# A change to a kernel

A Trainium2 kernel in raw Bass. Each change is traced through the code before it is run; then its result is given, and at the end why.

## The inputs

From the reference program:

~~~python
kernel_name = 'mk_xattn_ffn_d1_seqx_r2_d04c1f'
~~~

The reference program's inputs, by name, type and shape:

~~~text
x: float32 [8, 512, 512]
ctx_1024: float32 [8, 77, 512]
mask_BxSxS2_bk1: bool [8, 512, 77]
L0_xattn_W_merge: float32 [512, 512]
L0_xattn_b_merge: float32 [512]
L0_ffn_sim_matrix: float32 [512, 16]
L0_ffn_gates: float32 [16]
L0_ffn_q_proj: float32 [16, 512, 64]
L0_ffn_k_proj: float32 [16, 512, 64]
L0_ffn_v_proj: float32 [16, 512, 64]
L0_ffn_o_proj: float32 [16, 64, 512]
~~~

## The kernel

This version passes the check below. Parts that the changes do not touch are left out, as marked.

~~~python
from contextlib import ExitStack
import concourse.bass as bass
from concourse import mybir
ALU = mybir.AluOpType
ACT = mybir.ActivationFunctionType
AX = mybir.AxisListType
F32 = mybir.dt.float32
F32R = mybir.dt.float32r
U8 = mybir.dt.uint8
P = 128
NEG_INF = -1.0e9
CAUSAL_FILL = -1.0e30
LN_EPS = 1e-5
NORM_FLOOR = 1e-12
HEAD_SCALE = 0.125
# ... lines 16 to 23 left out
PROJECT_AT = {13: (0, 0), 15: (0, 1), 17: (1, 0), 18: (1, 1), 21: (2, 0), 23: (2, 1), 25: (3, 0), 26: (3, 1)}
STATS_SLOT, NORM_SLOT, H_T_SLOT, LOGITS_SLOT = 0, 1, 3, 4
LOGITS_T_SLOT = 5
class Seq:
    def __init__(self):
        self.base, self.k, self.static = 0, 0, 0
    def step(self):
        self.k += 1
        return self.base + self.k
# ... lines 33 to 40 left out
    def leave(self, per, turns):
        assert self.k == per, (self.k, per)
        self.base = self.static = self.first + per * turns
        self.k = 0
def products(a, b):
    return ((a[0], b[0]), (a[0], b[1]), (a[1], b[0]))
def cross_attention_then_experts_kernel(nc, x, ctx_in, mask, merge_t, bias, sim, gates, w_qkv, w_o, out):
    B, S, D = x.shape
    C = ctx_in.shape[1]
    E = sim.shape[1]
    DH = w_qkv.shape[2] // E // 3
    TILES = S // P
    KC = D // P
    Q3 = 3 * DH
    PAIRS = E // 2
    SLOTS = TILES * PAIRS
    OC = E * DH // P
    HALF = OC // 2
    CP = C + 1
    CE = CP + CP % 2
    assert TILES == 4 and KC == 4 and PAIRS == 8 and DH == 64 and SLOTS == 32 and B == 8
    W_COLS = w_qkv.shape[1] * w_qkv.shape[2]
    W_PIECE = W_COLS // B
    REV_TOP = float(E)
    x2_dram = nc.dram_tensor("x2_scratch", (B, S, D), F32, kind="Internal").ap()
    whole = ExitStack()
    with whole:
# ... lines 68 to 72 left out
            def sem(name):
                return stack.enter_context(nc.semaphore(name))
# ... lines 75 to 77 left out
        sb, _, sem, pair = alloc(whole)
        Wqkv = pair("Wqkv", [P, W_COLS])
        simn = pair("simn", [P, KC, E])
        ident = sb("ident", [P, P])
        ident_r = sb("ident_r", [P, P], F32R)
        causal_r = sb("causal_r", [P, P], F32R)
        rev = sb("rev", [P, E])
        neg_sig = sb("neg_sig", [P, E])
        neg_half = sb("neg_half", [P, TILES])
        const_ready = sem("const_ready")
        first = ExitStack()
        with first:
            sb, ps, sem, pair = alloc(first)
            X = [sb(f"X{p}", [P, TILES, D]) for p in range(2)]
            XR = [sb(f"XR{p}", [P, TILES, D]) for p in range(2)]
            CTX = [sb(f"CTX{p}", [C, D]) for p in range(2)]
            ctx = [pair(f"ctx{p}", [CP, D]) for p in range(2)]
            MASK = [sb(f"MASK{p}", [P, TILES, C], U8) for p in range(2)]
            ctx_centred = sb("ctx_centred", [C, D])
            ctxT = pair("ctxT", [P, KC, CE])
            xT = [pair(f"xT{p}", [P, S]) for p in range(2)]
            scoresT = sb("scoresT", [CE, S])
            keep = sb("keep", [P, TILES, C])
            fill = sb("fill", [P, TILES, C])
            scores = sb("scores", [P, TILES, C])
            E_un = sb("E_un", [P, TILES, C])
            att_f = sb("att_f", [P, TILES, CE])
            att = pair("att", [P, TILES, CE])
            G = pair("G", [CP, D])
            mergeT = pair("mergeT", [P, KC, D])
            stage = sb("stage", [P, W_PIECE])
            sim_f = sb("sim_f", [P, KC, E])
            sim_sq = sb("sim_sq", [P, KC, E])
            sim_ss = sb("sim_ss", [P, E])
            sim_rn = sb("sim_rn", [P, E])
            half_e = sb("half_e", [P, E])
            ones_f = sb("ones_f", [P, P])
            gate_e = sb("gate_e", [P, E])
            bias_f = sb("bias_f", [1, D])
            bias_p = pair("bias_p", [1, D])
            causal_f = sb("causal_f", [P, P])
# ... lines 119 to 122 left out
            ctx_mean = sb("ctx_mean", [C, 2])
            neg_max = sb("neg_max", [P, TILES])
            row_sum = sb("row_sum", [P, TILES])
# ... lines 126 to 128 left out
            psST = ps("psST")
            psS = ps("psS")
            psG = ps("psG")
            psX2 = [ps(f"psX2{p}") for p in range(2)]
            psCT_v = psCT[:, 0:KC * CE].rearrange("p (c k) -> p c k", c=KC)
            psS_v = psS[:, 0:TILES * CE].rearrange("p (t k) -> p t k", t=TILES)
            ld_x = [sem(f"ld_x{p}") for p in range(2)]
            ld_ctx = [sem(f"ld_ctx{p}") for p in range(2)]
            ld_mask = [sem(f"ld_mask{p}") for p in range(2)]
            ld_w = sem("ld_w")
            ld_merge = sem("ld_merge")
            ld_sim = sem("ld_sim")
            ld_gates = sem("ld_gates")
            ld_bias = sem("ld_bias")
            st_x2 = [sem(f"st_x2{p}") for p in range(2)]
            bias_placed = sem("bias_placed")
            pool_init = sem("pool_init")
            dve_init = sem("dve_init")
            act_init = sem("act_init")
            sim_normed = sem("sim_normed")
            sim_summed = sem("sim_summed")
            merge_hi = sem("merge_hi")
            merge_lo = sem("merge_lo")
            w_hi = sem("w_hi")
            w_lo = sem("w_lo")
# ... lines 154 to 159 stand in the diff
            xT_moved = sem("xT_moved")
            xT_hi = sem("xT_hi")
            xT_lo = sem("xT_lo")
            xT_used = sem("xT_used")
            scoresT_out = sem("scoresT_out")
            scores_moved = sem("scores_moved")
            scores_read = sem("scores_read")
            mask_ready = sem("mask_ready")
            var_ready = sem("var_ready")
            scale_ready = sem("scale_ready")
            max_ready = sem("max_ready")
            exp_done = sem("exp_done")
            inv_ready = sem("inv_ready")
            att_scaled = sem("att_scaled")
            att_hi = sem("att_hi")
            att_lo = sem("att_lo")
            G_summed = sem("G_summed")
            G_hi = sem("G_hi")
            G_lo = sem("G_lo")
            resid_kept = sem("resid_kept")
            x2_summed = sem("x2_summed")
# ... lines 181 to 200 stand in the diff
                @block.sync
                def _(sp):
                    def tiles_of(dram, i):
                        return dram[bass.ds(i, 1)].rearrange("b (t p) d -> p (b t) d", p=P)
                    sp.dma_start(CTX[0][:], ctx_in[0]).then_inc(ld_ctx[0], 16)
                    sp.dma_start(X[0][:], tiles_of(x, 0)).then_inc(ld_x[0], 16)
                    sp.dma_start(sim_f[:], sim.rearrange("(c p) e -> p c e", p=P)).then_inc(ld_sim, 16)
                    sp.dma_start(MASK[0][:], tiles_of(mask, 0)).then_inc(ld_mask[0], 16)
                    sp.dma_start(gate_e[:], gates.partition_broadcast(P)).then_inc(ld_gates, 16)
                    sp.dma_start(bias_f[:], bias).then_inc(ld_bias, 16)
                    sp.dma_start(CTX[1][:], ctx_in[1]).then_inc(ld_ctx[1], 16)
                    sp.dma_start(X[1][:], tiles_of(x, 1)).then_inc(ld_x[1], 16)
                    sp.dma_start(MASK[1][:], tiles_of(mask, 1)).then_inc(ld_mask[1], 16)
# ... lines 214 to 246 stand in the diff
                @block.gpsimd
                def _(pool):
                    pool.memset(neg_half[:], -0.5).then_inc(pool_init, 1)
                    pool.memset(half_e[:], -0.5).then_inc(pool_init, 1)
                    pool.memset(ones_f[:], 1.0).then_inc(pool_init, 1)
                    pool.wait_ge(pool_init, 3)
                    pool.affine_select(out=ident[:], in_=ones_f[:], compare_op=ALU.is_equal, fill=0.0, base=0,
                                       pattern=[[-1, P]], channel_multiplier=1).then_inc(pool_init, 1)
                    pool.memset(causal_f[:], 0.0).then_inc(pool_init, 1)
                    pool.wait_ge(pool_init, 5)
                    pool.affine_select(out=causal_f[:], in_=causal_f[:], compare_op=ALU.is_ge, fill=CAUSAL_FILL,
                                       base=0, pattern=[[-1, P]], channel_multiplier=1).then_inc(pool_init, 1)
                    pool.iota(rev[:], pattern=[[-1, E]], base=E, channel_multiplier=0,
                              allow_small_or_imprecise_dtypes=True).then_inc(pool_init, 1)
                    def power(m, p):
                        pool.wait_ge(var_ready, m + 1)
                        pool.tensor_tensor(row_scale[p][:], var_in[:], neg_half[:], ALU.pow).then_inc(scale_ready, 1)
# ... lines 264 to 302 stand in the diff
                            act.wait_ge(xT_used, KC * i + c - 1)
                        act.activation(xT[c % 2][0][:], psXT[c % 2][:], ACT.Copy).then_inc(xT_hi, 1)
                    def split_ahead(m):
                        act.wait_ge(ctxT_moved, m + 1)
                        if from_batch(m, 1):
                            act.wait_ge(xT_used, KC * m)
# ... lines 309 to 315 stand in the diff
                                act.activation(E_un[:, t, :], scores[:, t, :], ACT.Exp, bias=neg_max[:, t:t + 1],
                                               accum_out=row_sum[:, t:t + 1]).then_inc(exp_done, 1)
                        if score:
                            split_x(i, 2)
                        if back:
                            act.wait_ge(inv_ready, i)
                            if from_batch(i, 2):
                                act.wait_ge(att_lo, i - 1)
                                act.wait_ge(G_summed, i - 1)
                            for t in range(TILES):
                                last = act.activation(att_f[:, t, 0:C], E_un[:, t, :], ACT.Copy,
                                                      scale=row_inv[:, t:t + 1])
                            last.then_inc(att_scaled, 1)
                            act.wait_ge(att_scaled, i)
# ... lines 330 to 367 stand in the diff
                    own = Seq()
                    def link(ins):
                        ins.then_inc(dve_own, 1)
# ... lines 371 to 384 stand in the diff
                        dve.drain()
                        for t in range(TILES):
                            last = dve.bn_aggr(mv[:, t, :], stats[:, t, :])
                        link(last)
                        if from_batch(m, 1):
                            dve.wait_ge(scale_ready, m)
                        dve.tensor_scalar(var_in[:], mv[:, :, 1], LN_EPS, float(D), ALU.add, ALU.mult
                                          ).then_inc(var_ready, 1)
                    def split_x(i, c):
                        dve.wait_ge(xT_hi, KC * i + c + 1)
                        lo(xT[c % 2][1][:], psXT[c % 2][:], xT[c % 2][0][:], xT_lo)
                    def split_ahead(m):
                        dve.wait_ge(ctxT_hi, m + 1)
                        lo(ctxT[1][:, :, 0:C], psCT_v[:, :, 0:C], ctxT[0][:, :, 0:C], ctxT_lo)
                        split_x(m, 0)
                        split_x(m, 1)
                    def mask_scores(i, p):
                        dve.wait_ge(scores_moved, i + 1)
                        dve.wait_ge(scale_ready, i + 1)
                        dve.wait_ge(mask_ready, i + 1)
                        if from_batch(i, 1):
                            dve.wait_ge(exp_done, TILES * i)
                        for t in range(TILES):
                            last = dve.scalar_tensor_tensor(
                                out=scores[:, t, :], in0=psS_v[:, t, 0:C], scalar=row_scale[p][:, t:t + 1],
                                in1=keep[:, t, :], op0=ALU.mult, op1=ALU.mult)
                        last.then_inc(scores_read, 1)
# ... lines 412 to 433 stand in the diff
                        if score:
# ... lines 435 to 470 stand in the diff
                        pe.wait_ge(centred, m + 1)
                        if from_batch(m, 1):
                            pe.wait_ge(ctxT_lo, m)
                        for c in range(KC):
                            last = pe.transpose(psCT_v[:, c, 0:C], ctx_centred[:, c * P:(c + 1) * P],
                                                ident[0:C, 0:C])
                        last.then_inc(ctxT_moved, 1)
                    def move_x(m, p, c):
                        if c == 0:
                            pe.wait_ge(ld_x[p], 16 * turns(m, p))
                        if from_batch(m, 1) or c >= 2:
                            pe.wait_ge(xT_lo, KC * m + c - 1)
                        for t in range(TILES):
                            last = pe.transpose(psXT[c % 2][:, t * P:(t + 1) * P], X[p][:, t, c * P:(c + 1) * P],
                                                ident[:])
                        last.then_inc(xT_moved, 1)
                    def sum_scores(i, c):
                        pe.wait_ge(xT_lo, KC * i + c + 1)
                        if c == 0:
# ... lines 490 to 511 stand in the diff
                            pe.wait_ge(att_lo, i)
# ... lines 513 to 520 stand in the diff
                                                     start=(t == 0 and n == 0), stop=(t == TILES - 1 and n == 2))
                            last.then_inc(G_summed, 1)
                        if score:
                            pe.wait_ge(scoresT_out, i + 1)
                            if from_batch(i, 1):
                                pe.wait_ge(scores_read, i)
                            for t in range(TILES):
                                last = pe.transpose(psS_v[:, t, 0:C], scoresT[0:C, t * P:(t + 1) * P],
# ... lines 529 to 554 stand in the diff
def experts_block(nc, whole, alloc, x2_dram, w_o, out, Wqkv, simn, ident, ident_r, causal_r, rev, neg_sig,
                  neg_half, const_ready, sizes):
    B, S, D, E, DH, TILES, KC, Q3, PAIRS, SLOTS, OC, HALF = sizes
    N_TILES = B * TILES
    PW = 2 * Q3
    GK = 32 + E
    sb, ps, sem, pair = alloc(whole)
    Wo = pair("Wo", [P, OC, D])
    X2 = sb("X2", [P, D])
    H = sb("H", [P, D])
    hT = [pair(f"hT{p}", [P, D]) for p in range(2)]
# ... lines 566 to 577 left out
    resid = [sb(f"resid{p}", [P, D]) for p in range(2)]
    RW = [sb(f"RW{p}", [P, E]) for p in range(2)]
    RW_all = sb("RW_all", [P, N_TILES * E])
# ... lines 581 to 589 left out
    logit = sb("logit", [P, E])
    rank = sb("rank", [P, E])
    pick1 = sb("pick1", [P, E])
    picks = sb("picks", [P, E])
    other = sb("other", [P, E])
    active = sb("active", [P, E])
# ... lines 596 to 633 left out
    LOOP = B - 3
    def bodies(eng, body, seqs):
# ... lines 636 to 643 left out
        body(B - 1, True, True, False)
        body(B, False, True, False)
    def job_lists(k, b, qkv, attn, last_prep):
        j, g = divmod(k, PAIRS)
        prepare = qkv and (last_prep or j < TILES - 1)
        return j, g, prepare
# ... lines 650 to 660 left out
    with nc.Block() as block:
        @block.sync
        def _(sp):
            sp.dma_start(X2[:], x2_dram[0, 0:P, :]).then_inc(x2_in, 16)
# ... lines 665 to 668 left out
            def row(dram, b, t):
                return dram.rearrange("b (t p) d -> (b t) p d", p=P)[bass.ds(TILES * b + t, 1)].rearrange(
# ... lines 671 to 674 left out
            def load_resid(b, i):
                if not isinstance(b, int) or TILES * (b - 1) + i >= 2:
                    sp.wait_ge(y_out[i % 2], 16 * (2 * (b - 1) + i // 2))
                sp.dma_start(resid[i % 2][:], row(x2_dram, b - 1, i)).then_inc(res_in[i % 2], 16)
            def body(b, qkv, attn, prep):
                for j in range(TILES):
                    if qkv and (prep or j < TILES - 1):
                        sp.wait_ge(h_ready, TILES * b + j + 1)
                        sp.dma_start(X2[:], row(x2_dram, b, j + 1)).then_inc(x2_in, 16)
# ... lines 684 to 701 left out
        def _(pool):
            def powers(t, p):
                pool.wait_ge(pow_asked, t + 1)
                pool.tensor_tensor(pow_out[p][:], pow_in[:], neg_half[:, 0:2], ALU.pow).then_inc(pow_done, 1)
            def keep_gates(t, p):
                pool.wait_ge(rw_ready, t + 1)
                pool.tensor_copy(RW_all[:, bass.ds(t * E, E)], RW[p][:]).then_inc(rw_kept, 1)
# ... lines 709 to 716 left out
            for sign, base in (None, None), (1, 0), (-1, DH - 1):
                for p in range(2):
                    for row in (0, 32):
                        rows = probs[p][row:row + E, :].rearrange("k (c m) -> k c m", m=P)
# ... lines 721 to 733 left out
            def body(b, qkv, attn, prep):
                for k in range(SLOTS):
                    j, g, prepare = job_lists(k, b, qkv, attn, prep)
# ... lines 737 to 739 left out
                    if not attn and k % WO_EVERY == 0:
                        n = k // WO_EVERY
                        pool.wait_ge(wo_hi, n + 1)
                        pool.tensor_tensor(Wo[1][:, n, :], mixed_f[n % 2][:].rearrange("p a l -> p (a l)"),
                                           Wo[0][:, n, :].bitcast(F32), ALU.subtract).then_inc(wo_lo, 1)
                    if attn and k in GATES_AT:
# ... lines 746 to 752 left out
                        pool.tensor_tensor(twice, rw, inv, ALU.mult).then_inc(gates_divided, 1)
                    if attn and k in MIX_AT:
# ... lines 755 to 757 left out
                        pool.tensor_tensor(mixedT[1][:, pair_of, :], mixed_f[u % 2][:],
                                           mixedT[0][:, pair_of, :].bitcast(F32), ALU.subtract).then_inc(mix_lo, 1)
# ... lines 760 to 763 left out
        def _(act):
            moves = Seq()
            def copy_h(t, p):
                if not isinstance(t, int) or t >= 2:
                    act.wait_ge(qkv_summed, PAIRS * (t - 1))
                act.wait_ge(moved, moves.step())
                act.activation(hT[p][0][:], psT[moves.bank()][:], ACT.Copy).then_inc(moved_hi, 1)
            def gate(t):
                act.wait_ge(gate_in_ready, t + 1)
                act.activation(gate_exp[:], gate_in[:], ACT.Exp).then_inc(gate_exp_ready, 1)
            def copy_logits():
                act.wait_ge(moved, moves.step())
                act.activation(logitT[0:E, :], psT[moves.bank()][0:E, 0:P], ACT.Copy).then_inc(moved_hi, 1)
# ... lines 777 to 780 left out
            def body(b, qkv, attn, prep):
                for k in range(SLOTS):
                    j, g, prepare = job_lists(k, b, qkv, attn, prep)
# ... lines 784 to 791 left out
                    if attn and k in PROBS_T_AT:
# ... lines 793 to 797 left out
                        act.activation(keys_of(probsT[i // 2][0], i),
                                       psT[moves.bank()][:, 0:(i + 1) * P].rearrange("p (s l) -> p s l", l=P),
                                       ACT.Copy).then_inc(moved_hi, 1)
                    i = tile_copies(k, qkv, attn)
                    if i is not None:
# ... lines 803 to 809 left out
                        act.activation(qkT[0][:, :, i * P:(i + 1) * P], src, ACT.Copy).then_inc(moved_hi, 1)
                        act.activation(V[0][:, i, :, :], v_twice(i), ACT.Copy).then_inc(v_hi, 1)
# ... lines 812 to 817 left out
                    if attn and k in MIX_AT:
                        h, u = MIX_AT[k]
                        act.wait_ge(moved_lo, moves.step())
# ... lines 821 to 824 left out
                        act.activation(mixedT[0][:, 2 * u:2 * u + 2, :], mixed_f[u % 2][:], ACT.Copy).then_inc(mix_hi, 1)
                    if prepare and g == LOGITS_SLOT:
                        copy_logits()
                    if attn and k in SCORES_AT:
# ... lines 829 to 832 left out
                        act.activation(probs[i % 2][:, 0:(i + 1) * P], psM[:, 0:(i + 1) * P], ACT.Exp,
                                       bias=neg_mx[i % 2][:, 1:2], scale=HEAD_SCALE,
                                       accum_out=p_sum[i % 2][:]).then_inc(exp_done, 1)
                    if attn and k in VALUES_AT:
                        h = VALUES_AT[k]
                        act.wait_ge(valued, 2 * (b - 1) + h + 1)
                        act.activation(attT[h][:], psM[:, 0:2 * P], ACT.Copy).then_inc(attT_out, 1)
# ... lines 840 to 843 left out
        def _(dve):
            own, moves, his = Seq(), Seq(), Seq()
            def link(ins):
                ins.then_inc(own2, 1)
                dve.wait_ge(own2, own.step())
            def lo(dst, cols, dst_hi, view=None):
                moves.step()
                bank = psT[moves.bank()]
                src = bank[:, cols] if view is None else view(bank)
                dve.wait_ge(moved_hi, his.step())
                dve.tensor_tensor(dst, src, dst_hi.bitcast(F32), ALU.subtract).then_inc(moved_lo, 1)
            def row_stats(t):
                dve.wait_ge(x2_in, 16 * (t + 1))
                dve.bn_stats(stats[:], X2[:])
                dve.drain()
                link(dve.bn_aggr(mv[:], stats[:]))
                link(dve.tensor_scalar(pow_tmp[:, 0:1], mv[:, 1:2], LN_EPS, None, ALU.add))
                link(dve.reciprocal(pow_tmp[:, 1:2], pow_tmp[:, 0:1]))
                link(dve.scalar_tensor_tensor(out=pow_tmp[:, 1:2], in0=mv[:, 1:2], scalar=float(D),
                                              in1=pow_tmp[:, 1:2], op0=ALU.mult, op1=ALU.mult))
                dve.tensor_copy(pow_in[:, 0:1], pow_tmp[:, 0:1])
                dve.tensor_scalar(pow_in[:, 1:2], pow_tmp[:, 1:2], NORM_FLOOR ** 2, None, ALU.max
                                  ).then_inc(pow_asked, 1)
# ... lines 867 to 913 left out
            def body(b, qkv, attn, prep):
                for k in range(SLOTS):
                    j, g, prepare = job_lists(k, b, qkv, attn, prep)
# ... lines 917 to 999 left out
        def _(pe):
# ... lines 1001 to 1028 left out
            def body(b, qkv, attn, prep):
# ... lines 1030 to 1032 left out
                for k in range(SLOTS):
                    j, g, prepare = job_lists(k, b, qkv, attn, prep)
# ... lines 1035 to 1123 left out
                    if attn and k in PROJECT_AT:
                        i, part = PROJECT_AT[k]
# ... lines 1126 to 1138 left out
def kernel(x, ctx_1024, mask_BxSxS2_bk1, L0_xattn_W_merge, L0_xattn_b_merge, L0_ffn_sim_matrix, L0_ffn_gates,
# ... lines 1140 to 1144 left out
    E, D, DH = L0_ffn_q_proj.shape
# ... lines 1146 to 1172 left out
~~~

## The check

Each version is built for the chip and then run in the instruction-level simulator with its race detector on. The run must end, and the outputs must be finite and agree with the reference within bounds. A version can fail by a data race, a semaphore race, a deadlock, NaN or inf, wrong values, a read of memory that it has not written, or a refusal by the build. The simulator fills memory that was never written with NaN and refuses most reads of bytes that still belong to an earlier tile.

## Change 1, to the kernel above

~~~diff
--- before.py
+++ after.py
@@ -154,6 +154,7 @@
             ctx_hi = sem("ctx_hi")
             ctx_lo = sem("ctx_lo")
             centred = sem("centred")
+            ctx_summed = sem("ctx_summed")
             ctxT_moved = sem("ctxT_moved")
             ctxT_hi = sem("ctxT_hi")
             ctxT_lo = sem("ctxT_lo")
@@ -181,20 +182,22 @@
             x2_added = sem("x2_added")
             dve_own = sem("dve_own")
             def steps(eng, step, own=None, per=0):
-                step(0, 0, True, True, False)
-                step(1, 1, True, True, True)
+                step(0, 0, True, True, False, False)
+                step(1, 1, True, True, True, False)
                 with eng.Fori(0, (B - 4) // 2) as n:
                     if own:
                         own.enter(n, per)
                     for p in range(2):
-                        step(2 * n + 2 + p, p, True, True, True)
+                        step(2 * n + 2 + p, p, True, True, True, True)
                     if own:
                         own.leave(per, (B - 4) // 2)
-                step(B - 2, 0, True, True, True)
-                step(B - 1, 1, True, False, True)
-                step(B, 0, False, False, True)
+                step(B - 2, 0, True, True, True, True)
+                step(B - 1, 1, True, False, True, True)
+                step(B, 0, False, False, True, True)
+                step(B + 1, 1, False, False, False, True)
             def turns(i, p):
                 return i // 2 + 1 if isinstance(i, int) else (i - p) // 2 + 1
+            FREE = 2
             def from_batch(i, least):
                 return not isinstance(i, int) or i >= least
             with nc.Block() as block:
@@ -214,33 +217,32 @@
                     sp.dma_start(XR[1][:].rearrange("p t d -> p (t d)"), merge_t).then_inc(ld_merge, 16)
                     sp.wait_ge(act_init, 1)
                     sp.dma_start(G[0][C:CP, :].bitcast(F32), bias_p[0][:].bitcast(F32)).then_inc(bias_placed, 16)
-                    sp.wait_ge(dve_init, 1)
+                    sp.wait_ge(dve_init, 2)
                     sp.dma_start(G[1][C:CP, :].bitcast(F32), bias_p[1][:].bitcast(F32)).then_inc(bias_placed, 16)
                     w_flat = w_qkv.rearrange("p c n -> p (c n)")
-                    def step(i, p, score, ahead, back):
-                        j = i - 1
+                    def step(i, p, score, ahead, back, tail):
                         if score:
                             if from_batch(i, 1):
                                 sp.wait_ge(w_hi, i)
                                 sp.wait_ge(w_lo, i)
                             sp.dma_start(stage[:], w_flat[:, bass.ds(i * W_PIECE, W_PIECE)]).then_inc(ld_w, 16)
+                        if tail:
+                            for h in range(2):
+                                sp.wait_ge(x2_added, FREE + TILES * (i - 2) + 2 * h + 2)
+                                dst = x2_dram.rearrange("b (h t p) d -> (b h) p t d", p=P, h=2)
+                                sp.dma_start(dst[bass.ds(2 * (i - 2) + h, 1)].rearrange("a p t d -> p (a t) d"),
+                                             XR[p][:, 2 * h:2 * h + 2, :]).then_inc(st_x2[p], 16)
                         if ahead and not (isinstance(i, int) and i + 2 >= B):
-                            sp.wait_ge(centred, i + 1)
-                            sp.wait_ge(ctx_lo, i + 1)
-                            sp.dma_start(CTX[p][:], ctx_in[bass.ds(i + 2, 1)].rearrange("b c d -> (b c) d")
-                                         ).then_inc(ld_ctx[p], 16)
                             sp.wait_ge(xT_moved, KC * (i + 1))
                             sp.wait_ge(resid_kept, i + 1)
                             sp.wait_ge(var_ready, i + 1)
+                            sp.wait_ge(mask_ready, i + 1)
+                            sp.wait_ge(centred, i + 1)
+                            sp.wait_ge(ctx_lo, i + 1)
                             sp.dma_start(X[p][:], tiles_of(x, i + 2)).then_inc(ld_x[p], 16)
-                            sp.wait_ge(mask_ready, i + 1)
                             sp.dma_start(MASK[p][:], tiles_of(mask, i + 2)).then_inc(ld_mask[p], 16)
-                        if back:
-                            for h in range(2):
-                                sp.wait_ge(x2_added, TILES * j + 2 * h + 2)
-                                dst = x2_dram.rearrange("b (h t p) d -> (b h) p t d", p=P, h=2)
-                                sp.dma_start(dst[bass.ds(2 * j + h, 1)].rearrange("a p t d -> p (a t) d"),
-                                             XR[1 - p][:, 2 * h:2 * h + 2, :]).then_inc(st_x2[1 - p], 16)
+                            sp.dma_start(CTX[p][:], ctx_in[bass.ds(i + 2, 1)].rearrange("b c d -> (b c) d")
+                                         ).then_inc(ld_ctx[p], 16)
                     steps(sp, step)
                     for p in range(2):
                         sp.wait_ge(st_x2[p], 16 * B)
@@ -264,39 +266,32 @@
                     def masks(i, p):
                         pool.tensor_scalar(keep[:], MASK[p][:], -1.0, 1.0, ALU.mult, ALU.add)
                         pool.tensor_scalar(fill[:], MASK[p][:], NEG_INF, None, ALU.mult).then_inc(mask_ready, 1)
-                    def step(i, p, score, ahead, back):
+                    def step(i, p, score, ahead, back, tail):
+                        if score:
+                            pool.wait_ge(ld_mask[p], 16 * turns(i, p))
                         if back:
                             pool.wait_ge(att_hi, i)
                             pool.tensor_tensor(att[1][:], att_f[:], att[0][:].bitcast(F32), ALU.subtract
                                                ).then_inc(att_lo, 1)
                         if score:
-                            pool.wait_ge(ld_mask[p], 16 * turns(i, p))
-                            pool.wait_ge(ctx_hi, i + 1)
-                            if from_batch(i, 1):
-                                pool.wait_ge(max_ready, i)
-                            pool.tensor_tensor(ctx[p][1][0:C, :], CTX[p][:], ctx[p][0][0:C, :].bitcast(F32),
-                                               ALU.subtract).then_inc(ctx_lo, 1)
                             masks(i, p)
-                        if ahead:
-                            power(i + 1, 1 - p)
-                        if score:
                             pool.wait_ge(w_hi, i + 1)
                             dst = bass.ds(i * W_PIECE, W_PIECE)
                             pool.tensor_tensor(Wqkv[1][:, dst], stage[:], Wqkv[0][:, dst].bitcast(F32),
                                                ALU.subtract).then_inc(w_lo, 1)
+                        if ahead:
+                            power(i + 1, 1 - p)
+                        if score:
+                            pool.wait_ge(ctx_hi, i + 1)
+                            pool.tensor_tensor(ctx[p][1][0:C, :], CTX[p][:], ctx[p][0][0:C, :].bitcast(F32),
+                                               ALU.subtract).then_inc(ctx_lo, 1)
+                        if isinstance(i, int) and i == 0:
+                            pool.wait_ge(sim_summed, 2)
+                            pool.tensor_tensor(sim_rn[:], sim_ss[:], half_e[:], ALU.pow).then_inc(sim_normed, 1)
                     power(0, 0)
-                    pool.wait_ge(sim_summed, 2)
-                    pool.tensor_tensor(sim_rn[:], sim_ss[:], half_e[:], ALU.pow).then_inc(sim_normed, 1)
                     steps(pool, step)
                 @block.scalar
                 def _(act):
-                    act.wait_ge(ld_bias, 16)
-                    act.activation(bias_p[0][:], bias_f[:], ACT.Copy).then_inc(act_init, 1)
-                    act.wait_ge(ld_gates, 16)
-                    act.activation(gate_e[:], gate_e[:], ACT.Exp, scale=-1.0).then_inc(act_init, 1)
-                    act.wait_ge(pool_init, 6)
-                    act.activation(ident_r[:], ident[:], ACT.Copy).then_inc(const_ready, 1)
-                    act.activation(causal_r[:], causal_f[:], ACT.Copy).then_inc(const_ready, 1)
                     def split_x(i, c):
                         act.wait_ge(xT_moved, KC * i + c + 1)
                         if from_batch(i, 1) or c >= 2:
@@ -309,7 +304,16 @@
                         act.activation(ctxT[0][:, :, 0:C], psCT_v[:, :, 0:C], ACT.Copy).then_inc(ctxT_hi, 1)
                         split_x(m, 0)
                         split_x(m, 1)
-                    def step(i, p, score, ahead, back):
+                    def centre(m, p):
+                        act.wait_ge(ld_ctx[p], 16 * turns(m, p))
+                        if from_batch(m, 1):
+                            act.wait_ge(ctxT_moved, m)
+                        act.activation(ctx_centred[:], CTX[p][:], ACT.Copy, scale=-1.0 / D, accum_out=ctx_mean[:, 0:1]
+                                       ).then_inc(ctx_summed, 1)
+                        act.wait_ge(ctx_summed, m + 1)
+                        act.activation(ctx_centred[:], CTX[p][:], ACT.Identity, bias=ctx_mean[:, 0:1]
+                                       ).then_inc(centred, 1)
+                    def step(i, p, score, ahead, back, tail):
                         if back:
                             act.wait_ge(max_ready, i)
                             for t in range(TILES):
@@ -330,38 +334,51 @@
                             act.activation(att[0][:], att_f[:], ACT.Copy).then_inc(att_hi, 1)
                         if score:
                             split_x(i, 3)
-                            act.wait_ge(ld_ctx[p], 16 * turns(i, p))
-                            if from_batch(i, 2):
-                                act.wait_ge(x2_summed, TILES * (i - 1))
-                            else:
-                                act.wait_ge(dve_init, 2)
-                            act.activation(ctx[p][0][0:C, :], CTX[p][:], ACT.Copy).then_inc(ctx_hi, 1)
+                        if ahead:
+                            centre(i + 1, 1 - p)
+                        if score:
                             act.wait_ge(xT_used, KC * (i + 1))
                             if from_batch(i, 1):
                                 act.wait_ge(scores_moved, i)
                             act.activation(scoresT[:], psST[0:CE, :], ACT.Copy).then_inc(scoresT_out, 1)
+                            act.wait_ge(ld_w, 16 * (i + 1))
+                            dst = bass.ds(i * W_PIECE, W_PIECE)
+                            act.activation(Wqkv[0][:, dst], stage[:], ACT.Copy).then_inc(w_hi, 1)
+                        if back:
+                            act.wait_ge(G_summed, i)
+                            if from_batch(i, 2):
+                                act.wait_ge(x2_summed, TILES * (i - 1))
+                            act.activation(G[0][0:C, :], psG[0:C, :], ACT.Copy).then_inc(G_hi, 1)
+                        if score:
+                            if from_batch(i, 2):
+                                act.wait_ge(x2_summed, TILES * (i - 1))
+                            else:
+                                act.wait_ge(dve_init, 1)
+                            act.activation(ctx[p][0][0:C, :], CTX[p][:], ACT.Copy).then_inc(ctx_hi, 1)
+                        if isinstance(i, int) and i == 0:
+                            act.wait_ge(ld_merge, 16)
+                            act.activation(mergeT[0][:], XR[1][:], ACT.Copy).then_inc(merge_hi, 1)
+                        if ahead:
+                            split_ahead(i + 1)
+                        if score:
                             if from_batch(i, 2):
                                 act.wait_ge(st_x2[p], 32 * (turns(i, p) - 1))
                             elif i == 1:
                                 act.wait_ge(merge_lo, 1)
                             act.activation(XR[p][:], X[p][:], ACT.Copy).then_inc(resid_kept, 1)
-                        if back:
-                            act.wait_ge(G_summed, i)
-                            if from_batch(i, 2):
-                                act.wait_ge(x2_summed, TILES * (i - 1))
-                            act.activation(G[0][0:C, :], psG[0:C, :], ACT.Copy).then_inc(G_hi, 1)
-                        if isinstance(i, int) and i == 0:
-                            act.wait_ge(ld_merge, 16)
-                            act.activation(mergeT[0][:], XR[1][:], ACT.Copy).then_inc(merge_hi, 1)
+                        if isinstance(i, int) and i == 1:
                             act.wait_ge(sim_normed, 2)
                             act.activation(simn[0][:], sim_f[:], ACT.Copy).then_inc(sim_normed, 1)
-                        if ahead:
-                            split_ahead(i + 1)
-                        if score:
-                            act.wait_ge(ld_w, 16 * (i + 1))
-                            dst = bass.ds(i * W_PIECE, W_PIECE)
-                            act.activation(Wqkv[0][:, dst], stage[:], ACT.Copy).then_inc(w_hi, 1)
+                    centre(0, 0)
+                    act.wait_ge(dve_init, 1)
                     split_ahead(0)
+                    act.wait_ge(ld_bias, 16)
+                    act.activation(bias_p[0][:], bias_f[:], ACT.Copy).then_inc(act_init, 1)
+                    act.wait_ge(ld_gates, 16)
+                    act.activation(gate_e[:], gate_e[:], ACT.Exp, scale=-1.0).then_inc(act_init, 1)
+                    act.wait_ge(pool_init, 6)
+                    act.activation(ident_r[:], ident[:], ACT.Copy).then_inc(const_ready, 1)
+                    act.activation(causal_r[:], causal_f[:], ACT.Copy).then_inc(const_ready, 1)
                     steps(act, step)
                 @block.vector
                 def _(dve):
@@ -371,14 +388,7 @@
                         dve.wait_ge(dve_own, own.step())
                     def lo(dst, src, hi, signal):
                         dve.tensor_tensor(dst, src, hi.bitcast(F32), ALU.subtract).then_inc(signal, 1)
-                    def prepare(m, p):
-                        dve.wait_ge(ld_ctx[p], 16 * turns(m, p))
-                        link(dve.tensor_reduce(ctx_mean[:, 0:1], CTX[p][:], AX.X, ALU.add))
-                        link(dve.tensor_scalar(ctx_mean[:, 1:2], ctx_mean[:, 0:1], -1.0 / D, None, ALU.mult))
-                        if from_batch(m, 1):
-                            dve.wait_ge(ctxT_moved, m)
-                        dve.tensor_scalar(ctx_centred[:], CTX[p][:], ctx_mean[:, 1:2], None, ALU.add
-                                          ).then_inc(centred, 1)
+                    def row_stats(m, p):
                         dve.wait_ge(ld_x[p], 16 * turns(m, p))
                         for t in range(TILES):
                             dve.bn_stats(stats[:, t, :], X[p][:, t, :])
@@ -412,22 +422,36 @@
                         dve.wait_ge(scores_read, i + 1)
                         link(dve.tensor_tensor(scores[:], scores[:], fill[:], ALU.add))
                         dve.tensor_reduce(neg_max[:], scores[:], AX.X, ALU.max, negate=True).then_inc(max_ready, 1)
-                    def step(i, p, score, ahead, back):
-                        q = 1 - p
-                        j = i - 1
+                    def add_residual(i, p, t):
+                        dve.wait_ge(x2_summed, TILES * (i - 2) + t + 1)
+                        dve.wait_ge(resid_kept, i - 1)
+                        dve.tensor_tensor(XR[p][:, t, :], psX2[t % 2][:], XR[p][:, t, :], ALU.add
+                                          ).then_inc(x2_added, 1)
+                    def step(i, p, score, ahead, back, tail):
                         if back:
                             dve.wait_ge(exp_done, TILES * i)
                             dve.reciprocal(row_inv[:], row_sum[:]).then_inc(inv_ready, 1)
                         if score:
                             split_x(i, 2)
+                        if tail:
+                            add_residual(i, p, 0)
+                        if score:
                             split_x(i, 3)
+                        if tail:
+                            for t in range(1, 3):
+                                add_residual(i, p, t)
                         if isinstance(i, int) and i == 0:
+                            dve.wait_ge(ld_sim, 16)
+                            dve.tensor_tensor(sim_sq[:], sim_f[:], sim_f[:], ALU.mult).then_inc(dve_init, 1)
+                            dve.wait_ge(sim_summed, 1)
+                            dve.tensor_scalar(sim_ss[:], psG[:, 0:E], NORM_FLOOR ** 2, None, ALU.max
+                                              ).then_inc(sim_summed, 1)
                             dve.wait_ge(merge_hi, 1)
                             lo(mergeT[1][:], XR[1][:], mergeT[0][:], merge_lo)
-                            dve.wait_ge(sim_normed, 3)
-                            lo(simn[1][:], sim_f[:], simn[0][:], const_ready)
                         if ahead:
-                            prepare(i + 1, q)
+                            row_stats(i + 1, 1 - p)
+                        if tail:
+                            add_residual(i, p, 3)
                         if back:
                             dve.wait_ge(G_hi, i)
                             lo(G[1][0:C, :], psG[0:C, :], G[0][0:C, :], G_lo)
@@ -435,36 +459,28 @@
                             mask_scores(i, p)
                         if ahead:
                             split_ahead(i + 1)
-                        if back:
-                            dve.wait_ge(resid_kept, i)
-                            for t in range(TILES):
-                                dve.wait_ge(x2_summed, TILES * j + t + 1)
-                                dve.tensor_tensor(XR[q][:, t, :], psX2[t % 2][:], XR[q][:, t, :], ALU.add
-                                                  ).then_inc(x2_added, 1)
-                    dve.wait_ge(act_init, 1)
-                    lo(bias_p[1][:], bias_f[:], bias_p[0][:], dve_init)
+                        if isinstance(i, int) and i == 1:
+                            link(dve.tensor_scalar(gate_e[:], gate_e[:], 1.0, None, ALU.add))
+                            link(dve.reciprocal(gate_e[:], gate_e[:]))
+                            dve.tensor_scalar(neg_sig[:], gate_e[:], -1.0, None, ALU.mult).then_inc(const_ready, 1)
+                            dve.wait_ge(sim_normed, 1)
+                            for c in range(KC):
+                                last = dve.tensor_tensor(sim_f[:, c, :], sim_f[:, c, :], sim_rn[:], ALU.mult)
+                            last.then_inc(sim_normed, 1)
+                            dve.wait_ge(sim_normed, 3)
+                            lo(simn[1][:], sim_f[:], simn[0][:], const_ready)
+                    for part in range(2):
+                        dve.memset(ctxT[part][:].bitcast(F32), 0.0)
                     for p in range(2):
                         dve.memset(ctx[p][0][:].bitcast(F32), 1.0)
                         dve.memset(ctx[p][1][:].bitcast(F32), 0.0)
-                    dve.memset(att_f[:], 0.0)
-                    for part in range(2):
-                        last = dve.memset(ctxT[part][:].bitcast(F32), 0.0)
-                    last.then_inc(dve_init, 1)
-                    prepare(0, 0)
+                    dve.memset(att_f[:], 0.0).then_inc(dve_init, 1)
+                    dve.memset(row_sum[:], 1.0).then_inc(x2_added, FREE)
+                    split_ahead(0)
+                    row_stats(0, 0)
                     dve.wait_ge(act_init, 2)
-                    link(dve.tensor_scalar(gate_e[:], gate_e[:], 1.0, None, ALU.add))
-                    link(dve.reciprocal(gate_e[:], gate_e[:]))
-                    dve.tensor_scalar(neg_sig[:], gate_e[:], -1.0, None, ALU.mult).then_inc(const_ready, 1)
-                    dve.wait_ge(ld_sim, 16)
-                    dve.tensor_tensor(sim_sq[:], sim_f[:], sim_f[:], ALU.mult).then_inc(dve_init, 1)
-                    dve.wait_ge(sim_summed, 1)
-                    dve.tensor_scalar(sim_ss[:], psST[:, 0:E], NORM_FLOOR ** 2, None, ALU.max).then_inc(sim_summed, 1)
-                    dve.wait_ge(sim_normed, 1)
-                    for c in range(KC):
-                        last = dve.tensor_tensor(sim_f[:, c, :], sim_f[:, c, :], sim_rn[:], ALU.mult)
-                    last.then_inc(sim_normed, 1)
-                    split_ahead(0)
-                    steps(dve, step, own, 2 * 4)
+                    lo(bias_p[1][:], bias_f[:], bias_p[0][:], dve_init)
+                    steps(dve, step, own, 2 * 2)
                 @block.tensor
                 def _(pe):
                     def move_ctx(m):
@@ -490,22 +506,43 @@
                             pe.wait_ge(ctxT_lo, i + 1)
                             if from_batch(i, 1):
                                 pe.wait_ge(scoresT_out, i)
-                            else:
-                                pe.wait_ge(sim_summed, 2)
                         for n, (a, b) in enumerate(products(ctxT, xT[c % 2])):
                             last = pe.matmul(psST[0:CE, :], a[:, c, :], b[:],
                                              start=(c == 0 and n == 0), stop=(c == KC - 1 and n == 2))
                         last.then_inc(xT_used, 1)
-                    def step(i, p, score, ahead, back):
-                        q = 1 - p
-                        j = i - 1
+                    def sum_x2(i, p, t):
+                        if t == 0:
+                            pe.wait_ge(G_lo, i - 1)
+                            pe.wait_ge(ctx_lo, i - 1)
+                        pe.wait_ge(x2_added, FREE + TILES * (i - 2) + t - 1)
+                        for k, (a, b) in enumerate(products(ctx[p], G)):
+                            last = pe.matmul(psX2[t % 2][:], a[:, t * P:(t + 1) * P], b[:], start=(k == 0), stop=(k == 2))
+                        last.then_inc(x2_summed, 1)
+                    def step(i, p, score, ahead, back, tail):
                         if score:
                             sum_scores(i, 0)
                             move_x(i, p, 2)
+                        if tail:
+                            sum_x2(i, p, 0)
+                        if score:
                             sum_scores(i, 1)
                             move_x(i, p, 3)
+                        if tail:
+                            sum_x2(i, p, 1)
+                        if score:
                             sum_scores(i, 2)
+                        if tail:
+                            sum_x2(i, p, 2)
+                        if score:
                             sum_scores(i, 3)
+                        if tail:
+                            sum_x2(i, p, 3)
+                        if isinstance(i, int) and i == 0:
+                            pe.wait_ge(dve_init, 3)
+                            for c in range(KC):
+                                last = pe.matmul(psG[:, 0:E], ones_f[:], sim_sq[:, c, :], start=(c == 0),
+                                                 stop=(c == KC - 1))
+                            last.then_inc(sim_summed, 1)
                         if ahead:
                             move_ctx(i + 1)
                         if back:
@@ -513,8 +550,9 @@
                             if isinstance(i, int) and i == 1:
                                 pe.wait_ge(merge_lo, 1)
                                 pe.wait_ge(bias_placed, 32)
+                                pe.wait_ge(sim_summed, 2)
                             else:
-                                pe.wait_ge(G_lo, j)
+                                pe.wait_ge(G_lo, i - 1)
                             for t in range(TILES):
                                 for n, (a, b) in enumerate(products(att, mergeT)):
                                     last = pe.matmul(psG[0:CE, :], a[:, t, :], b[:, t, :],
@@ -529,26 +567,12 @@
                                                     ident[0:C, 0:C])
                             last.then_inc(scores_moved, 1)
                         if ahead:
-                            move_x(i + 1, q, 0)
-                            move_x(i + 1, q, 1)
-                        if back:
-                            pe.wait_ge(G_lo, i)
-                            pe.wait_ge(ctx_lo, i)
-                            for t in range(TILES):
-                                if from_batch(j, 1) or t >= 2:
-                                    pe.wait_ge(x2_added, TILES * j + t - 1)
-                                for k, (a, b) in enumerate(products(ctx[q], G)):
-                                    last = pe.matmul(psX2[t % 2][:], a[:, t * P:(t + 1) * P], b[:],
-                                                     start=(k == 0), stop=(k == 2))
-                                last.then_inc(x2_summed, 1)
+                            move_x(i + 1, 1 - p, 0)
+                            move_x(i + 1, 1 - p, 1)
                     pe.wait_ge(pool_init, 4)
                     move_ctx(0)
                     move_x(0, 0, 0)
                     move_x(0, 0, 1)
-                    pe.wait_ge(dve_init, 3)
-                    for c in range(KC):
-                        last = pe.matmul(psST[:, 0:E], ones_f[:], sim_sq[:, c, :], start=(c == 0), stop=(c == KC - 1))
-                    last.then_inc(sim_summed, 1)
                     steps(pe, step)
         experts_block(nc, whole, alloc, x2_dram, w_o, out, Wqkv, simn, ident, ident_r, causal_r, rev, neg_sig,
                       neg_half, const_ready, (B, S, D, E, DH, TILES, KC, Q3, PAIRS, SLOTS, OC, HALF))
~~~

### Trace

**1. Hunks in order.**
- Semaphores: adds `ctx_summed`.
- `steps`: gains a `tail` argument, a `step(B + 1, ...)` call and `FREE = 2`.
- SP: awaits `dve_init` 2. x2 stores move to the tail (batch i-2, `XR[p]`). The prefetch order becomes X, MASK, CTX behind six waits.
- Pool: order is att_lo, masks, w_lo, power, ctx_lo. The `max_ready` wait goes, and `sim_rn` moves to the end of step 0.
- ACT: new `centre`. The G, ctx, XR, simn and Wqkv copies are reordered, and the constants move after `split_ahead(0)`.
- DVE: `prepare` becomes `row_stats`. Adds `add_residual`, spread sim/gate work and a memset adding `FREE` to `x2_added`. `own` per is now 4.
- PE: `sum_x2` is interleaved, and the sim sum goes to `psG`.

**2. Trips.** B=8: steps 0 and 1, loop `(8-4)//2` = 2 trips with i=2,3 and 4,5, then 6, 7, 8 and 9. Tails run for i=2..9, so batches 0..7. Parity of i-2 equals p, and step 9 has p=1. `st_x2[p]` gets 4 batches x 2 halves x 16 = 128 = `16 * B`.

**3. `x2_added` arithmetic.** It starts at 2 from the `row_sum` memset. `sum_x2(2, 0, t)` awaits 1, 2, 3, 4. Values 3 and 4 are batch 0 adds t=0 and t=1, which free the two banks. `sum_x2(3, 1, 0)` awaits 5, which is batch 0 t=2, the last user of bank 0. `sum_x2(9, 1, 0)` awaits 29, which is batch 6 t=2. SP at i=2 awaits 4 and 6 (two and four adds); at i=9 it awaits 32 and 34, and the final count is 2+32=34. Is an increment of 2 on a Vector instruction allowed? The Trainium skill's overview lists compute semaphores as stepping by 1, while DMAs step by 16. No printed message refuses another amount, so this remains a risk rather than a shown fault.

**4. `row_sum` memset against ACT's `accum_out=row_sum`.** ACT's first Exp awaits `max_ready` 1, raised by a much later Vector instruction on a strict FIFO queue. The bytes are therefore settled.

**5. `centre`.** Pass one is Copy with scale -1/D, accumulating -mean into `ctx_mean[:, 0:1]`. Pass two adds it as an Identity bias. Is the accumulator read early on the same engine? `act.wait_ge(ctx_summed, m + 1)` stands between; counts are 1 for m=0 and 8 for m=7. Overwriting `ctx_centred` awaits `ctxT_moved` m, so batch m-1's transposes are finished. That also orders the old bias read, since PE awaited `centred`. The operands are SBUF with [C,1] pointers, legal on ScalarE.

**6. CTX reuse.** ACT's ctx_hi copy lost its `ld_ctx` wait, but `centre(i)` made the same wait earlier on ACT. Pool's read follows `ctx_hi`. SP reloads after `centred` i+1 and `ctx_lo` i+1, covering all four reads.

**7. Removed `max_ready` wait in Pool.** Could `masks(i)` overwrite `keep` or `fill` while `mask_scores(i-1)` reads them? For i>=1 with score, back is also true, so Pool has passed `att_hi` i. ACT raised that after `act.wait_ge(max_ready, i)`. The same chain protects `row_scale[1 - p]` before `power(i + 1, ...)`. The order survives the removal.

**8. ctx and G reuse.** At i=2 ACT awaits `x2_summed` 4, meaning batch 0's four products are finished, before writing G and `ctx[0]`. At i=8 it awaits 28, which the PE tail of step 8 supplies before its back part. `sum_x2` awaits `G_lo` i-1 and `ctx_lo` i-1; at i=9 both are 8, delivered in steps 8 and 7. DVE's and Pool's lo writes follow the hi signals. For i<2 the memset is covered by `dve_init` 1, whose instruction is the att_f memset, which follows the ctxT and ctx memsets. The bias rows were awaited with `bias_placed` 32 in step 1, before any G read.

**9. XR.** The residual add awaits `resid_kept` i-1, i.e. batch i-2 kept. ACT overwrites `XR[p]` at i=2 after `st_x2[0]` 32, which is both stores in full. `XR[1]` at i=1 awaits `merge_lo`. X is reloaded after `resid_kept`, `xT_moved` and `var_ready`, so its ACT, PE and DVE readers have finished.

**10. Is there a cycle in step i>=2?** PE: scores 0, move 2, x2 t0, scores 1, move 3, x2 t1, scores 2, x2 t2, scores 3, x2 t3. DVE: split 2, add 0, split 3, add 1, add 2, row_stats, add 3. PE t2 needs add 0, which needs t0. PE t3 needs add 1, which needs t1. DVE split 3 needs move 3, which precedes t1. SP's tail needs add 3, which needs `row_stats(i + 1)`, whose X was requested in SP step i-1. ACT's late XR copy awaits that tail store, and SP asks for `resid_kept` only after it. Pool's power awaits `row_stats(i + 1)`, which awaits `scale_ready` i+1 from Pool's previous step. No cycle remains.

**11. Start.** ACT `centre(0, 0)` needs only a load, and `dve_init` 1 comes from memsets. PE transposes, then both split; `row_stats(0, 0)` feeds Pool. ACT then raises `act_init` 2, DVE raises `dve_init` 2, and SP proceeds to the first stage DMA. In step 0 DVE's sim_sq makes `dve_init` 3, which PE awaits after its scores. DVE awaits `merge_hi`, raised by ACT after w_hi and ctx_hi; neither waits on Pool's power.

**12. Sim path on `psG`.** PE writes it in step 0, DVE reads it and raises `sim_summed` 2, and PE's first G product awaits that value. `psST` loses its sim user, so dropping its wait is sound. `sim_normed` runs 1 (Pool, step 0), 2 (DVE, step 1), 3 (ACT, step 1), each behind a wait for the previous value. The gate work in step 1 follows DVE's prologue wait `act_init` 2. `const_ready` still totals four.

**13. `own` count.** Per step the links are one in `row_stats` and one in `mask_scores`, so two steps give 4 = `2 * 2`. Gate links fall in step 1, outside the loop. The body of `enter` is left out, but links preceded the loop before as well.

**14. ctxT padding.** `ctxT[0]` is written by ACT after `act.wait_ge(dve_init, 1)`. DVE's `ctxT[1]` write awaits `ctxT_hi`, itself after that signal. PE's full-width CE reads therefore find zeros in the pad.

**15. Weighing.** No missing order, cycle or unwritten read was found. The riskiest new access is the ctx/G overwrite under delayed products, closed by `act.wait_ge(x2_summed, TILES * (i - 1))`. The leftover doubt is the Vector increment of 2. The forecast is that the version passes.

Verdict before the run: it passes the check (chance of passing: 84 in 100).

### Result

The version passed the check.

## Why change 1 passed

A near version failed with a data race:

~~~text
RaceCondition: Single-core race (core 0)
WRITE(ctxT_hi) without proper synchronization with prior op WRITE(ctxT_hi) which is DVE instruction #1, but this WRITE is only synchronized with DVE instructions through #0.
Prior Instruction I-710 : DVE Memset out=[dt.float32@ctxT_hi_set:[[312, 128], [1, 312]]] mode=Const constant=0 
Current Instruction I-354 : ACT Activation wait:S[ctxT_moved]>=1 out=[dt.float32r@ctxT_hi_set:[[312, 128], [78, 4], [1, 77]]] in=[dt.float32@psCT_set:[[512, 128], [78, 4], [1, 77]], 0, 1, 0] func=ActivationFunctionType.Copy  update:S[ctxT_hi]++1
~~~

From that version to this one:

~~~diff
--- before.py
+++ after.py
@@ -371,4 +371,5 @@
                             act.activation(simn[0][:], sim_f[:], ACT.Copy).then_inc(sim_normed, 1)
                     centre(0, 0)
+                    act.wait_ge(dve_init, 1)
                     split_ahead(0)
                     act.wait_ge(ld_bias, 16)
~~~

The easiest place to break is the first write of `ctxT[0]`. DVE clears it with `dve.memset(ctxT[part][:].bitcast(F32), 0.0)`, then ACT copies the transposes in with `act.activation(ctxT[0][:, :, 0:C], ...)`.

Before the change, DVE's removed `prepare(0, 0)` raised `centred` after those memsets. PE awaited `centred` before raising `ctxT_moved`, so ACT's wait on `ctxT_moved` also covered the memset. Now ACT's `centre(0, 0)` raises `centred`, and PE also awaits Pool's `pool_init`. Nothing in that chain passes through DVE.

The added `act.wait_ge(dve_init, 1)` before `split_ahead(0)` restores the order. `dve_init` 1 comes from the `att_f` memset, issued after both ctxT memsets; the Trainium skill's tensor and PSUM pages make VectorE's queue strict FIFO.

The near version lacks only that line. Its message pairs the DVE Memset of `ctxT_hi_set` (`[1, 312]`) with the ACT Activation waiting only `S[ctxT_moved]>=1` and writing `[78, 4], [1, 77]`. These writes overlap in columns 0 to 76 of each 78-column block, so a late memset could erase the transposed context. The message states the deciding rule: two writes of the same bytes on different engines need synchronization.

The trace in hindsight. The forecast was right. Step 14 decided it: it names ACT's write of `ctxT[0]` and `act.wait_ge(dve_init, 1)`, and follows DVE's `ctxT[1]` write through `ctxT_hi`. It presents this as padding only, while the near version's message shows the written columns themselves overlapping. Step 15 ranks the ctx/G overwrite as riskiest instead; its closing wait is genuine. 

Step 13 leans on the left-out body of `enter`, though its count of 2 links per step, 4 per trip, holds. Step 3's doubt is settled for the build and simulator: the memset adding `FREE` was accepted and waits were met. The Trainium skill's overview gives compute increments as 1, and the pass settles nothing about the chip.

To carry over. When a producing step moves from one engine to another, check which initial memsets its signal used to order, and that the first overwriting engine now waits on the memset engine directly or through a chain.
